# A change to a kernel

A Trainium2 kernel in raw Bass. Each change is traced through the code before it is run; then its result is given, and at the end why.

## The inputs

The reference program's inputs, by name, type and shape:

~~~text
dense_ctx: float32 [512, 16]
ids: int32 [512, 32]
tbl_0: float32 [1000, 128]
tbl_1: float32 [1250, 128]
tbl_2: float32 [1250, 128]
tbl_3: float32 [125000, 128]
tbl_4: float32 [12500, 128]
tbl_5: float32 [1000, 128]
tbl_6: float32 [12500, 128]
tbl_7: float32 [12500, 128]
tbl_8: float32 [12500, 128]
tbl_9: float32 [12500, 128]
tbl_10: float32 [1250, 128]
tbl_11: float32 [1000, 128]
tbl_12: float32 [1000, 128]
tbl_13: float32 [1000, 128]
tbl_14: float32 [1250, 128]
tbl_15: float32 [12500, 128]
tbl_16: float32 [1250, 128]
tbl_17: float32 [1250, 128]
tbl_18: float32 [1250, 128]
tbl_19: float32 [12500, 128]
tbl_20: float32 [12500, 128]
tbl_21: float32 [1000, 128]
tbl_22: float32 [1000, 128]
tbl_23: float32 [1000, 128]
tbl_24: float32 [1250, 128]
tbl_25: float32 [1250, 128]
tbl_26: float32 [1000, 128]
tbl_27: float32 [1000, 128]
tbl_28: float32 [1000, 128]
tbl_29: float32 [1250, 128]
tbl_30: float32 [1250, 128]
tbl_31: float32 [1250, 128]
W_top1: float32 [512, 512]
b_top1: float32 [512]
W_top2: float32 [512, 256]
b_top2: float32 [256]
W_top3: float32 [256, 1]
~~~

## The kernel

This version passes the check below. Lines that stand in the diff are not repeated here, as marked.

~~~python
import concourse.bass as bass
from concourse import mybir
# ... lines 3 to 39 stand in the diff
    with ctx:
        def sb(name, shape, dt):
            return ctx.enter_context(nc.sbuf_tensor(name, shape, dt))
        def pb(name, shape):
            return ctx.enter_context(nc.psum_tensor(name, shape, f32))
# ... lines 45 to 101 stand in the diff
        h1_done = sem("h1_done")
        h1_act = sem("h1_act")
# ... lines 104 to 497 stand in the diff
    place[iu, ju] = place[ju, iu] = np.arange(len(iu))
    w1 = np.zeros((JQ, 32, JC, H1), w_top1.dtype)
    for a in range(F):
        for j in range(a + 1, F):
            w1[j // JC, a, j % JC] = w_top1[place[SLOTS[a], SLOTS[j]]]
    w1[0, 16:16 + CTX, 0] = w_top1[len(iu):]
    small = np.concatenate([np.asarray(inputs["b_top1"]).reshape(N1, P).T,
# ... lines 505 to 514 stand in the diff
        "small": np.ascontiguousarray(small),
    }
def kernel(**inputs):
    import concourse.bacc as bacc
    from concourse.bass_utils import run_bass_kernel_spmd
    nc = bacc.Bacc("TRN2", target_bir_lowering=False, num_devices=1)
    arrays = layout(inputs)
    aps = [nc.dram_tensor(n, a.shape, mybir.dt.from_np(a.dtype), kind="ExternalInput").ap()
           for n, a in arrays.items()]
    y = nc.dram_tensor("y", (B, 1), mybir.dt.float32, kind="ExternalOutput").ap()
    build(nc, *aps, y)
    return run_bass_kernel_spmd(nc, [arrays], core_ids=[0]).results[0]["y"]
~~~

## The check

Each version is built for the chip and then run in the instruction-level simulator with its race detector on. The run must end, and the outputs must be finite and agree with the reference within bounds. A version can fail by a data race, a semaphore race, a deadlock, NaN or inf, wrong values, a read of memory that it has not written, or a refusal by the build. The simulator fills memory that was never written with NaN and refuses most reads of bytes that still belong to an earlier tile.

## Change 1, to the kernel above

~~~diff
--- before.py
+++ after.py
@@ -3,37 +3,30 @@
 from contextlib import ExitStack
 P = 128
 B, F, D = 512, 32, 128
-RB = 64
-ROUNDS = B // RB
-UNITS = 4
-UB = RB // UNITS
 ROWS = [1000, 1250, 1250, 125000, 12500, 1000, 12500, 12500, 12500, 12500, 1250, 1000, 1000, 1000,
         1250, 12500, 1250, 1250, 1250, 12500, 12500, 1000, 1000, 1000, 1250, 1250, 1000, 1000,
         1000, 1250, 1250, 1250]
-PICK = 8
-PICK_ROWS = 1000
-PICKED = [f for f in range(F) if ROWS[f] == PICK_ROWS][:PICK]
-SLOTS = [f for f in range(F) if f not in PICKED] + PICKED
-GF = F - PICK
-GA = UB * F // P
-G = UB * GF // P
-LAST = ROUNDS - 1
-DB = 2 * RB
-KP = 125
-KR = PICK_ROWS // KP
-SLOTS_IN = 2
+PICK = 12
+PICKED = sorted(range(F), key=lambda f: (ROWS[f], f))[:PICK]
+GATHERED = [f for f in range(F) if f not in PICKED]
+SLOTS = GATHERED + PICKED
+GF = len(GATHERED)
+KR = [-(-ROWS[f] // P) for f in PICKED]
+KRMAX = max(KR)
+CHUNK0 = [sum(KR[:t]) for t in range(PICK + 1)]
+STEPS = sorted(set(KR))
+BLK, GRP, SUB = 128, 64, 32
+BLOCKS = B // BLK
+BANKS = 5
+NB = BLOCKS * BANKS
+TB = 4
+TABLES_HELD, IDS_HELD, HOT, ROWS_HELD = 3, 4, 12, 6
 JQ, JC = 4, 8
 CTX = 16
 H1, H2 = 512, 256
 N1, N2 = H1 // P, H2 // P
-IDS0, IDS = 0, UNITS * GA
-IDS_LAST = IDS + (ROUNDS - 2) * UNITS * G
-START_ALL = IDS_LAST + UNITS * GA
-START = START_ALL + UNITS * GA
-IDCOLS = START + UNITS * G
 def build(nc, row_ids, pick_ids, tables, picked, context, w1, w2, small, y):
     f32, f32r, i32 = mybir.dt.float32, mybir.dt.float32r, mybir.dt.int32
-    f16 = mybir.dt.float16
     ALU = mybir.AluOpType
     ACT = mybir.ActivationFunctionType
     ctx = ExitStack()
@@ -45,57 +38,55 @@
         def sem(name):
             return ctx.enter_context(nc.semaphore(name))
         ident = sb("ident", [P, P], f32)
-        gate = sb("gate", [1, 3], f32)
-        id_sb = sb("id_sb", [P, IDCOLS], i32)
-        row_no = sb("row_no", [P, 3, UNITS * GA], i32)
-        rows = sb("rows", [P, 3, UNITS * GA, D], f32)
-        emb = sb("emb", [P, 2, RB, F], f32)
-        pick_id_sb = sb("pick_id_sb", [KP, PICK // 2, B], i32)
-        pick_row_sb = sb("pick_row_sb", [KP, KR, RB], i32)
-        pick_id = sb("pick_id", [KP, PICK, B], f16)
-        pick_row = sb("pick_row", [KP, KR, RB], f16)
-        onehot = sb("onehot", [KP, 2, PICK, KR, RB], f32r)
-        table = sb("table", [KP, SLOTS_IN, KR * D], f32)
-        high = sb("high", [KP, PICK, KR * D], f32r)
-        low = sb("low", [KP, PICK, KR * D], f32r)
+        id_sb = sb("id_sb", [P, 2, NB * TB], i32)
+        row_no = sb("row_no", [P, NB * TB], i32)
+        rows = sb("rows", [P, ROWS_HELD, TB, D], f32)
+        emb = sb("emb", [P, B, F], f32)
+        own_row_i = sb("own_row_i", [P, len(STEPS), KRMAX], i32)
+        own_row = sb("own_row", [P, len(STEPS), KRMAX], f32)
+        pick_id = sb("pick_id", [P, IDS_HELD, B], i32)
+        table = sb("table", [P, TABLES_HELD, KRMAX * D], f32)
+        high = sb("high", [P, TABLES_HELD, KRMAX * D], f32r)
+        low = sb("low", [P, TABLES_HELD, KRMAX * D], f32r)
+        onehot = sb("onehot", [P, HOT, B], f32r)
         feat = sb("feat", [P, JC, B], f32)
         w1_sb = sb("w1_sb", [P, JC, H1], f32)
         w2_sb = sb("w2_sb", [P, N1, H2], f32)
         small_sb = sb("small_sb", [P, N1 + 2 * N2], f32)
-        h1 = sb("h1", [P, N1, DB], f32)
-        h2 = sb("h2", [P, N2, DB], f32)
+        h1 = sb("h1", [P, 2, N1, BLK], f32)
+        h2 = sb("h2", [P, 2, N2, BLK], f32)
         y_row = sb("y_row", [1, B], f32)
         b1 = small_sb[:, 0:N1]
         b2 = small_sb[:, N1:N1 + N2]
         w3 = small_sb[:, N1 + N2:N1 + 2 * N2]
-        starts = id_sb[:, START_ALL:IDCOLS].bitcast(f32)
-        parts = [high, low]
-        turn_ps = [pb(f"turn_ps{i}", [P, 512]) for i in range(2)]
-        dot_ps = pb("dot_ps", [P, RB // 4, 2 * F])
-        pick_ps = pb("pick_ps", [P, PICK, RB])
-        h1_ps = [pb(f"h1_ps{i}", [P, N1 // 2, DB]) for i in range(2)]
-        h2_ps = pb("h2_ps", [P, 512])
-        ids_in = sem("ids_in")
-        pick_ids_in = [sem(f"pick_ids_in{h}") for h in range(2)]
+        turn_ps = [pb(f"turn_ps{i}", [P, TB * P]) for i in range(2)]
+        dot_ps = [pb(f"dot_ps{i}", [P, GRP // 4, 2 * F]) for i in range(2)]
+        pick_ps = [pb(f"pick_ps{i}", [P, B]) for i in range(2)]
+        h1_ps = pick_ps[0]
+        h2_ps = pick_ps[1]
+        y_ps = h2_ps[0:1, N2 * BLK:(N2 + 1) * BLK]
+        dots0 = dot_ps[0][:, :, :].rearrange("p g f -> p (g f)")
+        last_h1_ps = [h1_ps[:, 0:BLK], turn_ps[0][:, 0:BLK], dots0[:, 0:BLK], dots0[:, 512:512 + BLK]]
+        last_h2_ps = [h2_ps[:, 0:BLK], turn_ps[1][:, 0:BLK]]
+        LAST = BLOCKS - 1
+        row_ids_in = sem("row_ids_in")
+        pick_ids_in = [sem(f"pick_ids_in{t}") for t in range(PICK)]
         table_in = [sem(f"table_in{t}") for t in range(PICK)]
         context_in = sem("context_in")
         weights_in = sem("weights_in")
-        rows_in = [[sem(f"rows_in{p}_{u}") for u in range(UNITS)] for p in range(3)]
+        rows_in = [sem(f"rows_in{i}") for i in range(ROWS_HELD)]
         stored = sem("stored")
         ident_ready = sem("ident_ready")
-        pick_rows_made = sem("pick_rows_made")
-        pick_row_ready = sem("pick_row_ready")
-        pick_id_ready = sem("pick_id_ready")
+        own_rows_made = sem("own_rows_made")
+        own_row_ready = sem("own_row_ready")
         row_no_ready = sem("row_no_ready")
-        last_row_no_ready = sem("last_row_no_ready")
-        gate_passed = sem("gate_passed")
         high_ready = sem("high_ready")
         low_ready = sem("low_ready")
-        turned = sem("turned")
-        emb_ready = sem("emb_ready")
         onehot_ready = sem("onehot_ready")
         picked_done = sem("picked_done")
         pick_emb_ready = sem("pick_emb_ready")
+        turned = sem("turned")
+        emb_ready = sem("emb_ready")
         dots = sem("dots")
         feat_act = sem("feat_act")
         feat_dve = sem("feat_dve")
@@ -104,394 +95,356 @@
         h1_dve = sem("h1_dve")
         h2_done = sem("h2_done")
         h2_ready = sem("h2_ready")
-        last_h2_done = sem("last_h2_done")
         last_h2_act = sem("last_h2_act")
         y_done = sem("y_done")
         y_copied = sem("y_copied")
-        feat_v = feat[:, :, :].rearrange("p c (g s) -> p c g s", s=4)
-        def gathers(full):
-            return GA if full else G
-        def copy_dots(copy, r, quads, groups):
-            last = None
-            g0, gn = groups
+        def width(t):
+            return KR[t] * D
+        def copy_dots(copy, grp, quads, half=None):
+            g0, gn = (0, GRP // 4) if half is None else (half * GRP // 8, GRP // 8)
             for s in quads:
                 for q in range(JQ):
                     n = 16 if q == 0 else 32
                     j = F * (s % 2) + JC * q
-                    src = dot_ps[32 * s:32 * s + n, g0:g0 + gn, j:j + JC]
-                    last = copy(feat_v[32 * q:32 * q + n, :, bass.ds(r * (RB // 4) + g0, gn), s],
-                                src.rearrange("p g c -> p c g"))
+                    at = GRP * grp + s * (GRP // 4) + g0
+                    last = copy(feat[32 * q:32 * q + n, :, at:at + gn],
+                                dot_ps[grp % 2][32 * s:32 * s + n, g0:g0 + gn, j:j + JC].rearrange("p g c -> p c g"))
             return last
         block = ctx.enter_context(nc.Block())
         @block.sync
         def _(sp):
-            sp.dma_start(id_sb[:, :], row_ids).then_inc(ids_in, 16)
-            half = PICK // 2
+            sp.dma_start(id_sb[:, :, :], row_ids).then_inc(row_ids_in, 16)
             for t in range(PICK):
-                if t >= SLOTS_IN:
-                    sp.wait_ge(low_ready, t - SLOTS_IN + 1)
-                sp.dma_start(table[:, t % SLOTS_IN, :], picked[t]).then_inc(table_in[t], 16)
-                if t in (1, half):
-                    h = t // half
-                    if h:
-                        sp.wait_ge(pick_id_ready, 1)
-                    sp.dma_start(pick_id_sb[:, :, :].rearrange("p t b -> p (t b)"),
-                                 pick_ids[:, half * h * B:half * (h + 1) * B].broadcast_to([KP, half * B])
-                                 ).then_inc(pick_ids_in[h], 16)
+                if t >= IDS_HELD:
+                    sp.wait_ge(onehot_ready, CHUNK0[t - IDS_HELD + 1])
+                sp.dma_start(pick_id[:, t % IDS_HELD, :],
+                             pick_ids[t:t + 1, :].broadcast_to([P, B])).then_inc(pick_ids_in[t], 16)
+                if t >= TABLES_HELD:
+                    sp.wait_ge(low_ready, t - TABLES_HELD + 1)
+                sp.dma_start(table[:, t % TABLES_HELD, 0:width(t)],
+                             picked[P * CHUNK0[t]:P * CHUNK0[t + 1], :].rearrange("(p k) d -> p (k d)", k=KR[t])
+                             ).then_inc(table_in[t], 16)
             sp.dma_start(feat[16:16 + CTX, :, :], context).then_inc(context_in, 16)
-            for u in range(UNITS):
-                sp.wait_ge(turned, u + 1)
-                c = JC // UNITS
-                sp.dma_start(w1_sb[:, c * u:c * (u + 1), :], w1[:, c * u:c * (u + 1), :]).then_inc(weights_in, 16)
+            sp.dma_start(w1_sb[:, :, :], w1).then_inc(weights_in, 16)
             sp.dma_start(small_sb[:, :], small).then_inc(weights_in, 16)
             sp.dma_start(w2_sb[:, :, :], w2.rearrange("(c p) n -> p c n", p=P)).then_inc(weights_in, 16)
-            sp.wait_ge(y_copied, ROUNDS // 2)
+            sp.wait_ge(y_copied, BLOCKS)
             sp.dma_start(y.rearrange("b o -> o b"), y_row[:, :]).then_inc(stored, 16)
             sp.wait_ge(stored, 16)
         @block.gpsimd
         def _(pool):
-            def gather_round(r, par, full=False):
-                if isinstance(r, int):
-                    pool.wait_ge(row_no_ready if par < 2 else last_row_no_ready, 1)
-                else:
-                    pool.wait_ge(row_no_ready, r + 1)
-                    pool.tensor_tensor(gate[:, par:par + 1], gate[:, 2:3], gate[:, 2:3],
-                                       ALU.add).then_inc(gate_passed, 1)
-                n = gathers(full)
-                for u in range(UNITS):
-                    for c in range(n):
-                        pool.indirect_dma_start(
-                            rows[:, par, n * u + c, :], None, tables,
-                            bass.IndirectOffsetOnAxis(ap=row_no[:, par, n * u + c:n * u + c + 1], axis=0)
-                        ).then_inc(rows_in[par][u], 16)
+            for i, k in enumerate(STEPS):
+                pool.iota(own_row_i[:, i, 0:k], [[1, k]], base=0, channel_multiplier=k).then_inc(own_rows_made, 1)
             pool.memset(ident[:, :], 0.0).then_inc(ident_ready, 1)
-            pool.iota(pick_row_sb[:, :, :], [[1, KR], [0, RB]], base=0,
-                      channel_multiplier=KR).then_inc(pick_rows_made, 1)
-            pool.memset(gate[:, :], 0.0).then_inc(ident_ready, 1)
-            pool.wait_ge(ident_ready, 2)
+            pool.wait_ge(ident_ready, 1)
             pool.affine_select(out=ident[:, :], in_=ident[:, :], compare_op=ALU.not_equal, fill=1.0,
                                base=0, pattern=[[-1, P]], channel_multiplier=1).then_inc(ident_ready, 1)
-            gather_round(0, 0, full=True)
-            with pool.Fori(1, LAST, 2) as r:
-                gather_round(r, 1)
-                gather_round(r + 1, 0)
-            gather_round(LAST, 2, full=True)
+            pool.wait_ge(row_no_ready, 1)
+            for k in range(NB):
+                if k >= ROWS_HELD:
+                    pool.wait_ge(turned, k - ROWS_HELD + 1)
+                for i in range(TB):
+                    c = k * TB + i
+                    pool.indirect_dma_start(
+                        rows[:, k % ROWS_HELD, i, :], None, tables,
+                        bass.IndirectOffsetOnAxis(ap=row_no[:, c:c + 1], axis=0)
+                    ).then_inc(rows_in[k % ROWS_HELD], 16)
         @block.vector
         def _(dve):
-            def row_numbers(r, par, ready=row_no_ready):
-                if isinstance(r, int) and r in (0, LAST):
-                    at, n, start = (IDS_LAST if r else IDS0), UNITS * GA, 0
-                else:
-                    at, n, start = IDS + (r - 1) * (UNITS * G), UNITS * G, UNITS * GA
-                if not isinstance(r, int) or r == 2:
-                    dve.wait_ge(turned, UNITS * (r - 1))
-                if not isinstance(r, int):
-                    dve.wait_ge(gate_passed, r - 2)
-                dve.tensor_tensor(row_no[:, par, 0:n], id_sb[:, bass.ds(at, n)], starts[:, start:start + n],
-                                  ALU.add).then_inc(ready, 1)
-            def split(t):
-                dve.wait_ge(table_in[t], 16)
-                raw = table[:, t % SLOTS_IN, :]
-                dve.tensor_copy(high[:, t, :], raw).then_inc(high_ready, 1)
+            def split_low(t):
                 dve.wait_ge(high_ready, t + 1)
-                dve.tensor_tensor(low[:, t, :], raw, high[:, t, :], ALU.subtract).then_inc(low_ready, 1)
-            def make_onehot(r, par, half):
-                if not isinstance(r, int):
-                    dve.wait_ge(picked_done, 2 * r - 5 + half)
-                n = PICK // 2
-                ts = slice(n * half, n * half + n)
-                ids = pick_id[:, ts, bass.ds(r * RB, RB)]
-                dve.tensor_tensor(onehot[:, par, ts, :, :],
-                                  ids.unsqueeze(2).broadcast_to([KP, n, KR, RB]),
-                                  pick_row[:, :, :].unsqueeze(1).broadcast_to([KP, n, KR, RB]),
-                                  ALU.is_equal).then_inc(onehot_ready, 1)
+                if t >= TABLES_HELD:
+                    dve.wait_ge(picked_done, CHUNK0[t - TABLES_HELD + 1])
+                at = t % TABLES_HELD
+                dve.tensor_tensor(low[:, at, 0:width(t)], table[:, at, 0:width(t)], high[:, at, 0:width(t)],
+                                  ALU.subtract).then_inc(low_ready, 1)
+            def make_onehots(t):
+                dve.wait_ge(pick_ids_in[t], 16)
+                for k in range(KR[t]):
+                    c = CHUNK0[t] + k
+                    if c >= HOT:
+                        dve.wait_ge(picked_done, c - HOT + 1)
+                    i = STEPS.index(KR[t])
+                    dve.tensor_scalar(onehot[:, c % HOT, :], pick_id[:, t % IDS_HELD, :],
+                                      own_row[:, i, k:k + 1], None, ALU.is_equal).then_inc(onehot_ready, 1)
             def relu(out, sums, bias, n):
                 return dve.tensor_scalar(out, sums, bias[:, n:n + 1], 0.0, ALU.add, ALU.max)
-            def h1_relu(pair, n):
-                dve.wait_ge(h1_done, N1 * pair + n + 1)
-                relu(h1[:, n, :], h1_ps[n % 2][:, n // 2, :], b1, n).then_inc(h1_dve, 1)
-            def h2_relu(pair):
-                dve.wait_ge(h2_done, pair + 1)
+            def h1_relu(r, n):
+                dve.wait_ge(h1_done, r + 1)
+                relu(h1[:, r % 2, n, :], h1_ps[:, n * BLK:(n + 1) * BLK], b1, n).then_inc(h1_dve, 1)
+            def last_h1_relu(n):
+                dve.wait_ge(h1_done, LAST + n + 1)
+                relu(h1[:, LAST % 2, n, :], last_h1_ps[n], b1, n).then_inc(h1_dve, 1)
+            def h2_relu(r):
+                dve.wait_ge(h2_done, r + 1)
                 for n in range(N2):
-                    last = relu(h2[:, n, :], h2_ps[:, n * DB:(n + 1) * DB], b2, n)
+                    last = relu(h2[:, r % 2, n, :], h2_ps[:, n * BLK:(n + 1) * BLK], b2, n)
                 last.then_inc(h2_ready, 1)
-            def dots_out(r, half=None):
-                if half == 0:
-                    dve.wait_ge(dots, UNITS * r + UNITS // 2)
-                    copy_dots(dve.tensor_copy, r, (2, 3), (0, RB // 8))
-                else:
-                    dve.wait_ge(dots, UNITS * r + UNITS)
-                    copy_dots(dve.tensor_copy, r, (2, 3),
-                              (RB // 8, RB // 8) if half else (0, RB // 4)).then_inc(feat_dve, 1)
-            dve.wait_ge(ids_in, 16)
-            row_numbers(0, 0)
-            row_numbers(1, 1)
-            row_numbers(LAST, 2, last_row_no_ready)
+            def dots_out(grp):
+                dve.wait_ge(dots, 2 * grp + 2)
+                copy_dots(dve.tensor_copy, grp, (2, 3)).then_inc(feat_dve, 1)
+            def last_dots_out(grp):
+                for half in range(2):
+                    dve.wait_ge(dots, 2 * grp + half + 1)
+                    last = copy_dots(dve.tensor_copy, grp, (2, 3), half)
+                last.then_inc(feat_dve, 1)
+            dve.wait_ge(row_ids_in, 16)
+            dve.tensor_tensor(row_no[:, :], id_sb[:, 0, :], id_sb[:, 1, :].bitcast(f32), ALU.add).then_inc(row_no_ready, 1)
+            dve.wait_ge(own_rows_made, len(STEPS))
+            for i, k in enumerate(STEPS):
+                dve.tensor_copy(own_row[:, i, 0:k], own_row_i[:, i, 0:k]).then_inc(own_row_ready, 1)
+            dve.wait_ge(own_row_ready, len(STEPS))
             for t in range(PICK):
-                split(t)
-                if t in (2, 5):
-                    dve.wait_ge(pick_row_ready, 1)
-                    dve.wait_ge(pick_id_ready, t // 3 + 1)
-                    make_onehot(1, 1, t // 3)
-            row_numbers(2, 0)
-            make_onehot(2, 0, 0)
-            make_onehot(2, 0, 1)
+                split_low(t)
+                make_onehots(t)
             dots_out(0)
-            with dve.Fori(0, 2) as i:
-                make_onehot(2 * i + 3, 1, 0)
-                make_onehot(2 * i + 3, 1, 1)
-                row_numbers(2 * i + 3, 1)
-                dots_out(2 * i + 1)
-                make_onehot(2 * i + 4, 0, 0)
-                make_onehot(2 * i + 4, 0, 1)
-                h1_relu(i, 1)
-                row_numbers(2 * i + 4, 0)
-                dots_out(2 * i + 2)
-                h1_relu(i, 3)
-                h2_relu(i)
+            dots_out(1)
+            dots_out(2)
+            h1_relu(0, 1)
+            h1_relu(0, 3)
+            dots_out(3)
+            h2_relu(0)
+            h1_relu(1, 1)
+            h1_relu(1, 3)
+            dots_out(4)
+            h2_relu(1)
             dots_out(5)
-            dots_out(6)
             h1_relu(2, 1)
             h1_relu(2, 3)
-            dots_out(LAST, 0)
-            dots_out(LAST, 1)
             h2_relu(2)
-            h1_relu(3, 1)
-            h1_relu(3, 3)
-            dve.wait_ge(last_h2_done, 2)
-            relu(h2[:, 1, :], turn_ps[0][:, 0:DB], b2, 1).then_inc(h2_ready, 1)
+            dots_out(6)
+            last_dots_out(7)
+            last_h1_relu(1)
+            last_h1_relu(3)
+            dve.wait_ge(h2_done, LAST + 2)
+            relu(h2[:, LAST % 2, 1, :], last_h2_ps[1], b2, 1).then_inc(h2_ready, 1)
         @block.scalar
         def _(act):
-            def emb_out(r, par, u, full=False):
-                act.wait_ge(turned, UNITS * r + u + 1)
-                n = F if full else GF
-                act.activation(emb[:, par, UB * u:UB * (u + 1), 0:n],
-                               turn_ps[u % 2][:, 0:UB * n].rearrange("p (b f) -> p b f", f=n),
-                               ACT.Copy).then_inc(emb_ready, 1)
-            def pick_out(r, par):
-                act.wait_ge(picked_done, 2 * r)
-                act.activation(emb[:, par, :, GF:F].rearrange("p b t -> p t b"), pick_ps[:, :, :],
-                               ACT.Copy).then_inc(pick_emb_ready, 1)
             def copy(out, in_):
                 return act.activation(out, in_, ACT.Copy)
-            def dots_out(r, half=None):
-                if half == 0:
-                    act.wait_ge(dots, UNITS * r + UNITS // 2)
-                    copy_dots(copy, r, (0, 1), (0, RB // 8))
+            def split_high(t):
+                act.wait_ge(table_in[t], 16)
+                if t >= TABLES_HELD:
+                    act.wait_ge(picked_done, CHUNK0[t - TABLES_HELD + 1])
+                at = t % TABLES_HELD
+                copy(high[:, at, 0:width(t)], table[:, at, 0:width(t)]).then_inc(high_ready, 1)
+            def pick_out(t):
+                act.wait_ge(picked_done, CHUNK0[t + 1])
+                copy(emb[:, :, GF + t], pick_ps[t % 2][:, :]).then_inc(pick_emb_ready, 1)
+            def emb_out(k):
+                act.wait_ge(turned, k + 1)
+                r, u = divmod(k, BANKS)
+                if u == 0:
+                    out = emb[:, BLK * r:BLK * (r + 1), 16:20].rearrange("p (i b) f -> p i b f", i=TB)
                 else:
-                    act.wait_ge(dots, UNITS * r + UNITS)
-                    copy_dots(copy, r, (0, 1),
-                              (RB // 8, RB // 8) if half else (0, RB // 4)).then_inc(feat_act, 1)
-            def h1_relu(pair, n):
-                act.wait_ge(h1_done, N1 * pair + n + 1)
-                act.activation(h1[:, n, :], h1_ps[n % 2][:, n // 2, :], ACT.Relu,
+                    b0 = BLK * r + SUB * (u - 1)
+                    out = emb[:, b0:b0 + SUB, 0:16].rearrange("p b (i f) -> p i b f", i=TB)
+                copy(out, turn_ps[k % 2][:, :].rearrange("p (i b f) -> p i b f", i=TB, f=4)).then_inc(emb_ready, 1)
+            def dots_out(grp):
+                act.wait_ge(dots, 2 * grp + 2)
+                copy_dots(copy, grp, (0, 1)).then_inc(feat_act, 1)
+            def last_dots_out(grp, half):
+                act.wait_ge(dots, 2 * grp + half + 1)
+                last = copy_dots(copy, grp, (0, 1), half)
+                if half:
+                    last.then_inc(feat_act, 1)
+            def h1_relu(r, n):
+                act.wait_ge(h1_done, r + 1)
+                act.activation(h1[:, r % 2, n, :], h1_ps[:, n * BLK:(n + 1) * BLK], ACT.Relu,
                                bias=b1[:, n:n + 1]).then_inc(h1_act, 1)
-            def y_out(pair):
-                act.wait_ge(y_done, pair + 1)
-                act.activation(y_row[:, bass.ds(pair * DB, DB)], h2_ps[0:1, 2 * DB:3 * DB],
-                               ACT.Copy).then_inc(y_copied, 1)
-            def embs_out(r, par, units, full=False):
-                for u in units:
-                    emb_out(r, par, u, full)
-            act.wait_ge(pick_rows_made, 1)
-            copy(pick_row[:, :, :], pick_row_sb[:, :, :]).then_inc(pick_row_ready, 1)
-            for half in range(2):
-                ts = slice(PICK // 2 * half, PICK // 2 * (half + 1))
-                act.wait_ge(pick_ids_in[half], 16)
-                copy(pick_id[:, ts, :], pick_id_sb[:, :, :]).then_inc(pick_id_ready, 1)
-            embs_out(0, 0, (0, 1, 2, 3), full=True)
+            def last_h1_relu(n):
+                act.wait_ge(h1_done, LAST + n + 1)
+                act.activation(h1[:, LAST % 2, n, :], last_h1_ps[n], ACT.Relu,
+                               bias=b1[:, n:n + 1]).then_inc(h1_act, 1)
+            def y_out(r):
+                act.wait_ge(y_done, r + 1)
+                out = y_row[:, BLK * r:BLK * (r + 1)].rearrange("p (h g s) -> p h s g", h=2, s=4)
+                copy(out, y_ps.rearrange("p (h s g) -> p h s g", h=2, s=4)).then_inc(y_copied, 1)
+            split_high(0)
+            split_high(1)
+            split_high(2)
+            for t in range(PICK):
+                pick_out(t)
+                if t + 3 < PICK:
+                    split_high(t + 3)
+                if 1 <= t < 6:
+                    emb_out(t - 1)
+                elif 7 <= t < 11:
+                    emb_out(t - 2)
             dots_out(0)
-            pick_out(1, 1)
-            embs_out(1, 1, (0, 1))
-            pick_out(2, 0)
-            with act.Fori(0, 2) as i:
-                embs_out(2 * i + 1, 1, (2, 3))
-                dots_out(2 * i + 1)
-                h1_relu(i, 0)
-                embs_out(2 * i + 2, 0, (0, 1))
-                pick_out(2 * i + 3, 1)
-                embs_out(2 * i + 2, 0, (2, 3))
-                dots_out(2 * i + 2)
-                h1_relu(i, 2)
-                embs_out(2 * i + 3, 1, (0, 1))
-                pick_out(2 * i + 4, 0)
-                y_out(i)
-            embs_out(5, 1, (2, 3))
+            emb_out(9)
+            dots_out(1)
+            emb_out(10)
+            dots_out(2)
+            h1_relu(0, 0)
+            h1_relu(0, 2)
+            dots_out(3)
+            emb_out(11)
+            emb_out(12)
+            y_out(0)
+            h1_relu(1, 0)
+            h1_relu(1, 2)
+            emb_out(13)
+            dots_out(4)
+            emb_out(14)
+            y_out(1)
             dots_out(5)
-            embs_out(6, 0, (0, 1, 2, 3))
+            emb_out(15)
+            h1_relu(2, 0)
+            h1_relu(2, 2)
+            emb_out(16)
+            emb_out(17)
+            y_out(2)
             dots_out(6)
-            emb_out(LAST, 1, 0, full=True)
-            h1_relu(2, 0)
-            emb_out(LAST, 1, 1, full=True)
-            h1_relu(2, 2)
-            emb_out(LAST, 1, 2, full=True)
-            dots_out(LAST, 0)
-            emb_out(LAST, 1, 3, full=True)
-            dots_out(LAST, 1)
-            h1_relu(3, 0)
-            y_out(2)
-            h1_relu(3, 2)
-            act.wait_ge(last_h2_done, 1)
-            act.activation(h2[:, 0, :], h2_ps[:, 0:DB], ACT.Relu, bias=b2[:, 0:1]).then_inc(last_h2_act, 1)
+            emb_out(18)
+            last_dots_out(7, 0)
+            emb_out(19)
+            last_dots_out(7, 1)
+            last_h1_relu(0)
+            last_h1_relu(2)
+            act.wait_ge(h2_done, LAST + 1)
+            act.activation(h2[:, LAST % 2, 0, :], last_h2_ps[0], ACT.Relu, bias=b2[:, 0:1]).then_inc(last_h2_act, 1)
             y_out(3)
         @block.tensor
         def _(pe):
-            def turn(r, par, u, full=False):
-                n = gathers(full)
-                buf = 2 if isinstance(r, int) and r == LAST else par
-                landed = 64 if buf == 2 else 24 * r + (64 if par == 0 else 24)
-                pe.wait_ge(rows_in[buf][u], landed)
-                if u >= 2:
-                    pe.wait_ge(emb_ready, UNITS * r + u - 1)
-                for c in range(n):
-                    last = pe.transpose(turn_ps[u % 2][:, c * P:(c + 1) * P],
-                                        rows[:, buf, n * u + c, :], ident[:, :])
+            def pick(t):
+                if t >= 2:
+                    pe.wait_ge(pick_emb_ready, t - 1)
+                pe.wait_ge(low_ready, t + 1)
+                at, out = t % TABLES_HELD, pick_ps[t % 2][:, :]
+                for k in range(KR[t]):
+                    c = CHUNK0[t] + k
+                    pe.wait_ge(onehot_ready, c + 1)
+                    pe.matmul(out, high[:, at, D * k:D * (k + 1)], onehot[:, c % HOT, :],
+                              start=(k == 0), stop=False)
+                    pe.matmul(out, low[:, at, D * k:D * (k + 1)], onehot[:, c % HOT, :],
+                              start=False, stop=(k == KR[t] - 1)).then_inc(picked_done, 1)
+            def turn(k):
+                pe.wait_ge(rows_in[k % ROWS_HELD], 16 * TB * (k // ROWS_HELD + 1))
+                if k >= 2:
+                    pe.wait_ge(emb_ready, k - 1)
+                for i in range(TB):
+                    last = pe.transpose(turn_ps[k % 2][:, i * P:(i + 1) * P], rows[:, k % ROWS_HELD, i, :], ident[:, :])
                 last.then_inc(turned, 1)
-            def dot(r, par, u):
-                pe.wait_ge(emb_ready, UNITS * r + u + 1)
-                for b in range(UB * u, UB * (u + 1), 2):
-                    s, g = b % 4, b // 4
-                    e = emb[:, par, b:b + 2, :].rearrange("p b f -> p (b f)")
-                    last = pe.matmul(dot_ps[32 * s:32 * s + 64, g, :], e, e, start=True, stop=True,
-                                     tile_position=(0, 32 * s))
+            def dot(grp, half):
+                r = grp // 2
+                pe.wait_ge(emb_ready, BANKS * r + 2 * (grp % 2) + half + 2)
+                if half == 0 and grp >= 2:
+                    pe.wait_ge(feat_act, grp - 1)
+                    pe.wait_ge(feat_dve, grp - 1)
+                for i in range(GRP // 4 * half, GRP // 4 * (half + 1)):
+                    g, h = divmod(i, 2)
+                    b = GRP * grp + 2 * i
+                    e = emb[:, b:b + 2, :].rearrange("p b f -> p (b f)")
+                    last = pe.matmul(dot_ps[grp % 2][64 * h:64 * h + 64, g, :], e, e, start=True, stop=True,
+                                     tile_position=(0, 64 * h))
                 last.then_inc(dots, 1)
-            def pick(r, par, half, first=False):
-                pe.wait_ge(onehot_ready, 2 * r + half - 1)
-                if half == 0 and not first:
-                    pe.wait_ge(pick_emb_ready, r - 1)
-                n = PICK // 2
-                for t in range(n * half, n * half + n):
-                    if first:
-                        pe.wait_ge(low_ready, t + 1)
-                    for k in range(KR):
-                        for m, part in enumerate(parts):
-                            last = pe.matmul(pick_ps[:, t, :], part[:, t, D * k:D * (k + 1)],
-                                             onehot[:, par, t, k, :], start=(k == 0 and m == 0),
-                                             stop=(k == KR - 1 and m == len(parts) - 1))
-                last.then_inc(picked_done, 1)
-            def layer1(pair, half):
-                if half == 0:
-                    pe.wait_ge(feat_act, 2 * pair + 2)
-                    pe.wait_ge(feat_dve, 2 * pair + 2)
-                for n in (2 * half, 2 * half + 1):
-                    if half == 1:
-                        pe.wait_ge(h1_dve if n % 2 else h1_act, 2 * pair + 1)
+            def layer1(r):
+                pe.wait_ge(feat_act, 2 * r + 2)
+                pe.wait_ge(feat_dve, 2 * r + 2)
+                if r:
+                    pe.wait_ge(h1_act, 2 * r)
+                    pe.wait_ge(h1_dve, 2 * r)
+                for n in range(N1):
+                    out = last_h1_ps[n] if r == LAST else h1_ps[:, n * BLK:(n + 1) * BLK]
                     for c in range(JC):
-                        last = pe.matmul(h1_ps[n % 2][:, n // 2, :], w1_sb[:, c, n * P:(n + 1) * P],
-                                         feat[:, c, bass.ds(pair * DB, DB)], start=(c == 0), stop=(c == JC - 1))
-                    last.then_inc(h1_done, 1)
-            def add_layer2(out, n, c):
-                return pe.matmul(out, w2_sb[:, c, n * P:(n + 1) * P], h1[:, c, :],
-                                 start=(c == 0), stop=(c == N1 - 1))
-            def layer2(pair):
-                pe.wait_ge(h1_act, 2 * pair + 2)
-                pe.wait_ge(h1_dve, 2 * pair + 2)
+                        last = pe.matmul(out, w1_sb[:, c, n * P:(n + 1) * P],
+                                         feat[:, c, BLK * r:BLK * (r + 1)], start=(c == 0), stop=(c == JC - 1))
+                    if r == LAST or n == N1 - 1:
+                        last.then_inc(h1_done, 1)
+            def layer2(r):
+                pe.wait_ge(h1_act, 2 * r + 2)
+                pe.wait_ge(h1_dve, 2 * r + 2)
+                if r:
+                    pe.wait_ge(h2_ready, r)
+                    pe.wait_ge(y_copied, r)
                 for n in range(N2):
                     for c in range(N1):
-                        last = add_layer2(h2_ps[:, n * DB:(n + 1) * DB], n, c)
+                        last = pe.matmul(h2_ps[:, n * BLK:(n + 1) * BLK], w2_sb[:, c, n * P:(n + 1) * P],
+                                         h1[:, r % 2, c, :], start=(c == 0), stop=(c == N1 - 1))
                 last.then_inc(h2_done, 1)
             def last_layer2():
-                outs = [h2_ps[:, 0:DB], turn_ps[0][:, 0:DB]]
-                pe.wait_ge(y_copied, 3)
-                pe.wait_ge(h1_act, 8)
+                pe.wait_ge(h2_ready, LAST)
+                pe.wait_ge(y_copied, LAST)
                 for c in range(N1):
-                    if c == 1:
-                        pe.wait_ge(h1_dve, 7)
-                    if c == 3:
-                        pe.wait_ge(h1_dve, 8)
+                    pe.wait_ge(h1_dve if c % 2 else h1_act, 2 * LAST + c // 2 + 1)
                     for n in range(N2):
-                        mm = add_layer2(outs[n], n, c)
+                        last = pe.matmul(last_h2_ps[n], w2_sb[:, c, n * P:(n + 1) * P], h1[:, LAST % 2, c, :],
+                                         start=(c == 0), stop=(c == N1 - 1))
                         if c == N1 - 1:
-                            mm.then_inc(last_h2_done, 1)
+                            last.then_inc(h2_done, 1)
             def last_layer3():
-                y_ps = h2_ps[0:1, 2 * DB:3 * DB]
                 pe.wait_ge(last_h2_act, 1)
-                pe.matmul(y_ps, w3[:, 0:1], h2[:, 0, :], start=True, stop=False)
-                pe.wait_ge(h2_ready, 4)
-                pe.matmul(y_ps, w3[:, 1:2], h2[:, 1, :], start=False, stop=True).then_inc(y_done, 1)
-            def layer3(pair):
-                pe.wait_ge(h2_ready, pair + 1)
+                pe.matmul(y_ps, w3[:, 0:1], h2[:, LAST % 2, 0, :], start=True, stop=False)
+                pe.wait_ge(h2_ready, LAST + 1)
+                pe.matmul(y_ps, w3[:, 1:2], h2[:, LAST % 2, 1, :], start=False, stop=True).then_inc(y_done, 1)
+            def layer3(r):
+                pe.wait_ge(h2_ready, r + 1)
                 for c in range(N2):
-                    last = pe.matmul(h2_ps[0:1, 2 * DB:3 * DB], w3[:, c:c + 1], h2[:, c, :],
-                                     start=(c == 0), stop=(c == N2 - 1))
+                    last = pe.matmul(y_ps, w3[:, c:c + 1], h2[:, r % 2, c, :], start=(c == 0), stop=(c == N2 - 1))
                 last.then_inc(y_done, 1)
-            def dots_free(r):
-                pe.wait_ge(feat_act, r)
-                pe.wait_ge(feat_dve, r)
-            def rest_of_round(r, par):
-                pe.wait_ge(pick_emb_ready, r)
-                turn(r, par, 2)
-                turn(r, par, 3)
-                dots_free(r)
-                for u in range(UNITS):
-                    dot(r, par, u)
-            pe.wait_ge(ident_ready, 3)
-            pick(1, 1, 0, first=True)
-            turn(0, 0, 0, full=True)
-            turn(0, 0, 1, full=True)
-            dot(0, 0, 0)
-            turn(0, 0, 2, full=True)
-            dot(0, 0, 1)
-            turn(0, 0, 3, full=True)
-            dot(0, 0, 2)
-            dot(0, 0, 3)
-            pick(1, 1, 1, first=True)
-            pick(2, 0, 0)
-            turn(1, 1, 0)
-            turn(1, 1, 1)
-            pick(2, 0, 1)
+            def dot_group(grp):
+                dot(grp, 0)
+                dot(grp, 1)
+            pe.wait_ge(ident_ready, 2)
+            for t in range(PICK):
+                pick(t)
+                if 1 <= t < 6:
+                    turn(t - 1)
+                elif 7 <= t < 11:
+                    turn(t - 2)
+            pe.wait_ge(pick_emb_ready, PICK)
+            dot_group(0)
+            dot_group(1)
+            turn(9)
+            dot_group(2)
+            turn(10)
+            dot_group(3)
             pe.wait_ge(context_in, 16)
-            pe.wait_ge(weights_in, 96)
-            with pe.Fori(0, 2) as i:
-                rest_of_round(2 * i + 1, 1)
-                pick(2 * i + 3, 1, 0)
-                layer1(i, 0)
-                turn(2 * i + 2, 0, 0)
-                turn(2 * i + 2, 0, 1)
-                pick(2 * i + 3, 1, 1)
-                rest_of_round(2 * i + 2, 0)
-                layer1(i, 1)
-                pick(2 * i + 4, 0, 0)
-                layer2(i)
-                turn(2 * i + 3, 1, 0)
-                turn(2 * i + 3, 1, 1)
-                pick(2 * i + 4, 0, 1)
-                layer3(i)
-            rest_of_round(5, 1)
-            turn(6, 0, 0)
-            turn(6, 0, 1)
-            rest_of_round(6, 0)
-            turn(LAST, 1, 0, full=True)
-            layer1(2, 0)
-            turn(LAST, 1, 1, full=True)
-            dots_free(LAST)
-            dot(LAST, 1, 0)
-            layer1(2, 1)
-            turn(LAST, 1, 2, full=True)
-            dot(LAST, 1, 1)
-            dot(LAST, 1, 2)
-            turn(LAST, 1, 3, full=True)
-            dot(LAST, 1, 3)
+            pe.wait_ge(weights_in, 48)
+            layer1(0)
+            turn(11)
+            turn(12)
+            layer2(0)
+            layer3(0)
+            layer1(1)
+            turn(13)
+            dot_group(4)
+            layer2(1)
+            turn(14)
+            layer3(1)
+            dot_group(5)
+            turn(15)
+            layer1(2)
+            turn(16)
             layer2(2)
-            layer1(3, 0)
+            turn(17)
             layer3(2)
-            layer1(3, 1)
+            dot_group(6)
+            turn(18)
+            dot(7, 0)
+            turn(19)
+            dot(7, 1)
+            layer1(LAST)
             last_layer2()
             last_layer3()
 def layout(inputs):
     import numpy as np
     ids = np.asarray(inputs["ids"])
     tbl = [np.asarray(inputs[f"tbl_{f}"]) for f in range(F)]
-    start = np.cumsum([0] + [ROWS[f] for f in SLOTS])[:F].astype(np.float32)
+    start = np.cumsum([0] + [ROWS[f] for f in GATHERED])[:GF].astype(np.float32)
     def by_gather(a):
-        return np.ascontiguousarray(a.reshape(-1, P).T)
-    starts = np.concatenate([
-        by_gather(np.broadcast_to(start, (RB, F))), by_gather(np.broadcast_to(start[:GF], (RB, GF)))], axis=1)
-    row_ids = np.concatenate([
-        by_gather(ids[:RB, SLOTS]), by_gather(ids[RB:-RB, SLOTS[:GF]]), by_gather(ids[-RB:, SLOTS]),
-        starts.view(ids.dtype)], axis=1)
+        out = []
+        for r in range(BLOCKS):
+            of = a[BLK * r:BLK * (r + 1)]
+            out += [of[SUB * i:SUB * (i + 1), 16:20] for i in range(TB)]
+            out += [of[SUB * u:SUB * (u + 1), 4 * i:4 * i + 4] for u in range(BLK // SUB) for i in range(TB)]
+        return np.stack([x.reshape(P) for x in out], axis=1)
+    starts = by_gather(np.broadcast_to(start, (B, GF)))
+    row_ids = np.stack([by_gather(ids[:, GATHERED]), starts.view(ids.dtype)], axis=1)
+    order = np.arange(B).reshape(B // GRP, GRP // 4, 4).transpose(0, 2, 1).reshape(B)
     context = np.zeros((CTX, JC, B), np.float32)
-    context[:, 0] = np.asarray(inputs["dense_ctx"]).T
+    context[:, 0] = np.asarray(inputs["dense_ctx"])[order].T
     w_top1 = np.asarray(inputs["W_top1"])
     place = np.zeros((F, F), np.int64)
     iu, ju = np.triu_indices(F, k=1)
@@ -505,10 +458,10 @@
                             np.asarray(inputs["b_top2"]).reshape(N2, P).T,
                             np.asarray(inputs["W_top3"]).reshape(N2, P).T], axis=1)
     return {
-        "row_ids": row_ids,
-        "pick_ids": np.ascontiguousarray(ids[:, PICKED].T).reshape(1, PICK * B),
-        "tables": np.concatenate([tbl[f] for f in SLOTS]),
-        "picked": np.stack([tbl[f] for f in PICKED]).reshape(PICK, KP, KR * D),
+        "row_ids": np.ascontiguousarray(row_ids),
+        "pick_ids": np.ascontiguousarray(ids[:, PICKED].T),
+        "tables": np.concatenate([tbl[f] for f in GATHERED]),
+        "picked": np.concatenate([np.pad(tbl[f], ((0, P * k - ROWS[f]), (0, 0))) for f, k in zip(PICKED, KR)]),
         "context": context,
         "w1": w1.reshape(P, JC, H1),
         "w2": np.asarray(inputs["W_top2"]),
~~~

### Trace

1. Hunks, in order.
- Constants: `PICK = 12`, `GF = 20`, `NB = 20`, `TB = 4`, rings `3, 4, 12, 6`; `f16` removed.
- Allocations: whole-batch `emb`; rings `rows`, `pick_id`, `table/high/low`, `onehot`; `own_row`. PSUM `turn_ps`×2, `dot_ps`×2, `pick_ps`×2, with `h1_ps = pick_ps[0]`, `h2_ps = pick_ps[1]`. New semaphores.
- `copy_dots` and sync: new `feat` column order, ring waits, three weight DMAs.
- gpsimd: two iotas, 80 gathers; `gate` removed.
- vector: `split_low`, `make_onehots`, relus; scalar: `split_high`, `pick_out`, `emb_out`, relus, `y_out`.
- tensor: `pick`, `turn`, `dot`, layers, unrolled.
- `layout`: `by_gather`, `order`, padded `picked`.

2. Constants. Eleven tables have 1000 rows (0, 5, 11, 12, 13, 21, 22, 23, 26, 27, 28) and the twelfth pick has 1250. So `KR` is eleven 8s and one 10, `CHUNK0 = 0, 8, …, 88, 98`, `STEPS = [8, 10]`.

3. Space. SBUF bytes per partition: 512 + 640 + 320 + 12288 + 65536 + 160 + 8192 + 46080 + 24576 + 16384 + 16384 + 4096 + 32 + 4096 + 2048 + 2048 = 203392, against about 212992 usable, 9600 spare. PSUM: `turn_ps` 2 banks, `dot_ps` 16×64×4 = 4096 bytes each, so 4 banks, `pick_ps` 2 banks. Total 8 of 8.

4. Pick rings. Can a slot be overwritten while it is read?
- `table` t=3 waits `low_ready >= 1`; `split_low(0)` followed `high_ready >= 1`, so both readers of slot 0 are finished.
- `pick_id` t=4 waits `onehot_ready >= CHUNK0[1] = 8`, all eight one-hots of t=0; t=11 waits 64, covering t=7.
- `high` and `low` t=3 wait `picked_done >= 8`; t=11 waits `CHUNK0[9] = 72`, the end of t=8 in slot 2.
- `onehot` c=12 waits `picked_done >= 1`; c=97 waits 86, chunk 85 in slot 1.
- `pick(t)` waits `pick_emb_ready >= t - 1`, which is `pick_out(t - 2)` in the same bank.
- `own_row` is written over `0:k`, read at columns below `k`, behind `dve.wait_ge(own_row_ready, len(STEPS))`. Tables are touched over `0:width(t)` only.
Operands: the one-hot takes an i32 stream and an f32 pointer scalar, both SBUF from partition 0; ids below 1250 are exact in fp32. Whether ScalarE may write `f32r` into `high`, the Trainium skill does not say.

5. Gathers. Four DMAs share `rows_in[k % 6]`. `turn(0)` waits 64, `turn(6)` 128, `turn(19)` on slot 1 waits 16·4·4 = 256. Could later increments fill an earlier count? Round k=6 is issued behind `pool.wait_ge(turned, 1)`, after the wait for 64 has passed, so each wait meets only its full total. `ident_ready` reaches 2 by the memset and the select, matching `pe.wait_ge(ident_ready, 2)`. `weights_in` has three DMAs and a wait for 48. The `gate` waits left with the per-round `row_no`, now written once before `row_no_ready`.

6. Progress. In the loops PE runs turns 0–4 and 5–8 and ScalarE the same `emb_out` indices; `turn(k)` needs `emb_ready >= k - 1`. `split_low(3)` needs `split_high(3)`, which follows `pick_out(0)` and needs 8 chunks, all issued earlier. After the loop `dot` needs `emb_ready` 2, 3 / 4, 5 / 7, 8 / 9, 10 / 12, 13 / 14, 15 / 17, 18 / 19, 20, and each `emb_out` precedes on ScalarE the `dots_out` that depends on it. `layer1(1)` needs `feat` 4, `layer1(2)` 6, `layer1(3)` 8; `layer2(1)` needs `y_copied >= 1` from `y_out(0)`, ahead of `h1_relu(1, 0)`. `h1_done` counts 1, 2, 3, then 4–7, matching `LAST + n + 1`; `h2_done` counts 1–3, then 4, 5. No cycle appears.

7. Indices. `dot` puts batch `64·grp + 2(2g + h) + s % 2 = 64·grp + 4g + s` in quadrant s; `copy_dots` stores it at column `64·grp + 16s + g`. `order` and the `(h g s)` view in `y_out` apply the same permutation. `by_gather` yields 4 + 16 columns per block, matching `emb_out` for u=0 (features 16:20) and u=1–4 (features 0:16). The context DMA writes partitions 16–31 of `feat`, the q=0 copies partitions 0–15. The values line up.

8. PSUM banks other than `h1_ps`.
- `dot_ps`: ScalarE reads quadrants 0, 1 and VectorE 2, 3. The Trainium skill (PSUM — Partial Sum Buffer) reports different quadrants of one bank as clean. Reuse waits on `feat_act` and `feat_dve >= grp - 1`. The last half 0 reads g=0–7, the first bank, while PE writes g=8–15, the second.
- `h2_ps`: `layer2` write, `h2_relu` after `h2_done`, `layer3` after `h2_ready`, `y_out` after `y_done`, next `layer2` after `y_copied`; a strict chain.
- Last block: `turn_ps[0]` is free by `emb_ready >= 19`, `turn_ps[1]` by 20, `dots0` by `feat >= 8`, `h1_ps` by `h1_act`, `h1_dve >= 6`. The four `last_h1_ps` entries lie in four banks.

9. `h1_ps` for r = 0, 1, 2. Before the change ScalarE read `h1_ps[0]` and VectorE `h1_ps[1]`, through `h1_ps[n % 2]`. Now `h1_ps` is one `[P, 512]` fp32 tensor, 2048 bytes, one bank. PE writes are separated: `pe.wait_ge(pick_emb_ready, PICK)` comes first, and `h1_done` rises only at `n == N1 - 1`. The readers:
- ScalarE: `act.wait_ge(h1_done, r + 1)`, then `h1_ps[:, n * BLK:(n + 1) * BLK]` for n=0, 2, columns 0:128 and 256:384.
- VectorE: `dve.wait_ge(h1_done, r + 1)`, then the same expression for n=1, 3, columns 128:256 and 384:512.
Does anything order the two engines? For r=0 each comes from its own `dots_out(2)`, waits for `h1_done >= 1`, and reads all 128 partitions. VectorE has no wait on `h1_act`, ScalarE none on `h1_dve`. Only PE waits on those counts, in `layer2(0)`, after both pairs of reads, so no chain runs through PE. The same increment releases both. For r=1 and r=2 the waits are 2 and 3 with the same shape. The Trainium skill (PSUM — Partial Sum Buffer) states that any two different engines on one bank × quadrant collide, a ScalarE read against a VectorE read included, at disjoint columns too, and that colliding readers get wrong data. These reads are a bank conflict that nothing orders.

10. Weighing. Space fits, the rings and DMA counts close, no deadlock was found and the layout is consistent. The `f32r` output on ScalarE remains open and no printed line decides it. The one fault shown by the printed lines is step 9: the missing order holds on every schedule and is first met at `h1_relu(0, 0)` against `h1_relu(0, 1)`. Both accesses are reads, so a detector that reports only pairs with a write would let the run pass. The forecast is a PSUM bank conflict on `pick_ps[0]`, reported as a data race.

Verdict before the run: it fails with a data race (chance of passing: 30 in 100).

### Result

The version failed with a data race.

~~~text
PsumBankConflict: PSUM bank conflict (core 0): Activation READ(pick_ps0) and the earlier DVE READ(pick_ps0) both use PSUM bank 6, partitions 0-31, and nothing orders them: the earlier instruction is DVE instruction #139 and engine Activation is only synchronized with DVE instructions through #129.
Prior Instruction I-632 : DVE TensorScalarPtr wait:S[h1_done]>=1 out=[dt.float32@h1_set+384:[[1024, 128], [1, 128]]] in=[dt.float32@pick_ps0_set+384:[[512, 128], [1, 128]], dt.float32@small_sb_set+3:[[8, 128], [1, 1]], 0] op0=AluOpType.add reverse0=False op1=AluOpType.max reverse1=False apply_transpose=False is_tensor_scalar_addr=False is_scalar_tensor_tensor=False is_tensor_tensor_scan=False negate_second_output=False  update:S[h1_dve]++1
Current Instruction I-819 : ACT Activation wait:S[h1_done]>=1 out=[dt.float32@h1_set:[[1024, 128], [1, 128]]] in=[dt.float32@pick_ps0_set:[[512, 128], [1, 128]], dt.float32@small_sb_set:[[8, 128], [1, 1]], 1, 0] func=ActivationFunctionType.Relu  update:S[h1_act]++1
~~~

## Trying a fix

Step 9 found this fault. I-819 is ScalarE's `h1_relu(0, 0)` and I-632 VectorE's `h1_relu(0, 1)`, both behind `h1_done` >= 1 on `pick_ps0`, bank 6. With all eight banks taken, a repair has to order the two readers for r = 0, 1, 2; VectorE can wait on `h1_act`.

~~~diff
--- before.py
+++ after.py
@@ -172,4 +172,5 @@
             def h1_relu(r, n):
                 dve.wait_ge(h1_done, r + 1)
+                dve.wait_ge(h1_act, 2 * r + 2)
                 relu(h1[:, r % 2, n, :], h1_ps[:, n * BLK:(n + 1) * BLK], b1, n).then_inc(h1_dve, 1)
             def last_h1_relu(n):
~~~

VectorE now reads only after both ScalarE reads of the block, at counts 2, 4 and 6. ScalarE's next read of the bank follows VectorE's through `h1_dve`, PE and `h1_done`. The new risk is a deadlock, but everything ahead of ScalarE's two relus needs only PE and VectorE work issued before that block's relus. The last block uses separate banks. What remains is a later fault that the first one hid. Chance of passing: 88 in 100.

The patched version passed the check.

The run confirms that ordering the two readers clears the conflict; the patched version was not run on a chip. The patch cures it, giving up the overlap of the relus. The cause misnames I-632: offset "+384" is column 3 · 128, `h1_relu(0, 3)`. "has to order" is too strong: one engine could take all four reads. "only PE and VectorE work" leaves out Pool's gathers, which `turn` needs before `emb_out`, and the DMAs that `sp` issues, such as those behind `table_in` and `weights_in`; none of these waits for a relu of the `h1` sums.

## Why change 1 failed

The rule, from the Trainium skill (PSUM — Partial Sum Buffer), is that two engines must not access one bank × quadrant at once, reads at disjoint columns included. By that page a chip raises `PSUM_COLLISION` and colliding readers mostly get wrong data (not run on a chip). Before the change the engines split the reads the same way, but `h1_ps[n % 2]` gave each its own bank.

The trace in hindsight. The forecast was right, and step 9 decided it. Step 10 says "first met at `h1_relu(0, 0)` against `h1_relu(0, 1)`"; the message pairs `h1_relu(0, 0)` with the read at column 384, n=3. Step 9's "Only PE waits on those counts, in `layer2(0)`" omits `layer1(1)`, which also waits for 2, likewise after both pairs of reads. The result settles step 10's doubt: the detector reports a read against a read. The `f32r` write into `high` from ScalarE, left open in steps 4 and 10, was accepted by the build, and the patched version passed with it. The trace named no second fault, and the run of the patched version showed none.

To carry over. When a change merges or aliases PSUM tensors, recompute the bank and quadrants of every TensorE, ScalarE and VectorE access, and check that something orders any two accesses by different engines to one bank × quadrant, even reads of disjoint columns. A semaphore that releases both engines at the same count does not order them.
